# Linear-attention denominator: epsilon folded into the head sum, one fewer VectorE step on even tiles, and s_chain recounted

A Trainium2 kernel in raw Bass, reviewed for correctness before it was run.

## The reference

~~~python
import numpy as np
import jax
import jax.numpy as jnp
def _softmax(x, axis=-1):
    return jax.nn.softmax(x, axis=axis)
def _gelu(x):
    return jax.nn.gelu(x, approximate=True)
def _silu(x):
    return jax.nn.silu(x)
def _sigmoid(x):
    return jax.nn.sigmoid(x)
def _layernorm(x, axis=-1, eps=1e-05):
    m = jnp.mean(x, axis=axis, keepdims=True)
    v = jnp.var(x, axis=axis, keepdims=True)
    return (x - m) / jnp.sqrt(v + eps)
def _scatter_add(tgt, idx, src, axis=0):
    return tgt.at[idx].add(src)
def _segment_sum(src, seg, n):
    return jax.ops.segment_sum(src, seg, n)
kernel_name = 'mk_sandwich_d1_jaxref_r8_3201db'
def setup_inputs(seed: int=0):
    np.random.seed(seed)
    _w = jnp.asarray
    def _L0_attn_setup():
        import jax, jax.numpy as jnp
        import numpy as np
        NUM_HEADS = 16
        EMBED_DIM = 128
        def _linear_attention(x, Wq, bq, Wk, bk, Wv, bv, Wo, bo):
            B, S, D = x.shape
            H = NUM_HEADS
            hd = D // H
            v = (x @ Wv + bv).reshape(B, S, H, hd)
            q = (x @ Wq + bq).reshape(B, S, H, hd)
            k = (x @ Wk + bk).reshape(B, S, H, hd)
            q = jax.nn.elu(q) + 1.0
            k = jax.nn.elu(k) + 1.0
            qT = q.transpose(1, 0, 2, 3)
            kT = k.transpose(1, 0, 2, 3)
            vT = v.transpose(1, 0, 2, 3)
            s0 = jnp.zeros((B, H, hd, hd), dtype=x.dtype)
            z0 = jnp.zeros((B, H, hd), dtype=x.dtype)
            def step(carry, qkv):
                s, z = carry
                q_i, k_i, v_i = qkv
                s = s + jnp.einsum('bhd,bhm->bhdm', k_i, v_i)
                z = z + k_i
                qs = jnp.einsum('bhd,bhdm->bhm', q_i, s)
                qz = jnp.einsum('bhd,bhd->bh', q_i, z)[..., None]
                return ((s, z), qs / (qz + 1e-06))
            (_, _), values = jax.lax.scan(step, (s0, z0), (qT, kT, vT))
            values = values.transpose(1, 0, 2, 3).reshape(B, S, D)
            return values @ Wo + bo
        key = jax.random.key(seed)
        ks = jax.random.split(key, 6)
        B, S, D = (4, 256, EMBED_DIM)
        sc = 1.0 / np.sqrt(D)
        return {'x': jax.random.normal(ks[0], (B, S, D), dtype=jnp.float32), 'mask': jnp.ones((B, S), dtype=jnp.int32), 'Wq': jax.random.normal(ks[1], (D, D), dtype=jnp.float32) * sc, 'bq': jnp.zeros((D,), dtype=jnp.float32), 'Wk': jax.random.normal(ks[2], (D, D), dtype=jnp.float32) * sc, 'bk': jnp.zeros((D,), dtype=jnp.float32), 'Wv': jax.random.normal(ks[3], (D, D), dtype=jnp.float32) * sc, 'bv': jnp.zeros((D,), dtype=jnp.float32), 'Wo': jax.random.normal(ks[4], (D, D), dtype=jnp.float32) * sc, 'bo': jnp.zeros((D,), dtype=jnp.float32)}
    _L0_attn_in = _L0_attn_setup()
    def _L0_ffn_setup():
        import jax, jax.numpy as jnp
        import numpy as np
        E = 16
        H = 128
        F = 256
        TOP_K = 1
        B, S = (2, 128)
        key = jax.random.key(seed)
        ks = jax.random.split(key, 7)
        s = 0.02
        return {'hidden_states': jax.random.normal(ks[0], (B, S, H), jnp.float32), 'w_router': jax.random.normal(ks[1], (E, H), jnp.float32) * s, 'gate_up_proj': jax.random.normal(ks[2], (E, H, 2 * F), jnp.float32) * s, 'down_proj': jax.random.normal(ks[3], (E, F, H), jnp.float32) * s, 'w_gate': jax.random.normal(ks[4], (F, H), jnp.float32) * s, 'w_up': jax.random.normal(ks[5], (F, H), jnp.float32) * s, 'w_down': jax.random.normal(ks[6], (H, F), jnp.float32) * s}
    _L0_ffn_in = _L0_ffn_setup()
    _d = {'L0_attn_x': _L0_attn_in['x'], 'L0_attn_mask': _L0_attn_in['mask'], 'L0_attn_Wq': _L0_attn_in['Wq'], 'L0_attn_bq': _L0_attn_in['bq'], 'L0_attn_Wk': _L0_attn_in['Wk'], 'L0_attn_bk': _L0_attn_in['bk'], 'L0_attn_Wv': _L0_attn_in['Wv'], 'L0_attn_bv': _L0_attn_in['bv'], 'L0_attn_Wo': _L0_attn_in['Wo'], 'L0_attn_bo': _L0_attn_in['bo'], 'L0_ffn_w_router': _L0_ffn_in['w_router'], 'L0_ffn_gate_up_proj': _L0_ffn_in['gate_up_proj'], 'L0_ffn_down_proj': _L0_ffn_in['down_proj'], 'L0_ffn_w_gate': _L0_ffn_in['w_gate'], 'L0_ffn_w_up': _L0_ffn_in['w_up'], 'L0_ffn_w_down': _L0_ffn_in['w_down']}
    _x0 = _d['L0_attn_x']
    _d['L0_attn_x'] = jax.random.normal(jax.random.fold_in(jax.random.key(seed), 1), (16, 256, 128), dtype=_x0.dtype)
    del _x0
    return _d
def reference(L0_attn_x, L0_attn_mask, L0_attn_Wq, L0_attn_bq, L0_attn_Wk, L0_attn_bk, L0_attn_Wv, L0_attn_bv, L0_attn_Wo, L0_attn_bo, L0_ffn_w_router, L0_ffn_gate_up_proj, L0_ffn_down_proj, L0_ffn_w_gate, L0_ffn_w_up, L0_ffn_w_down):
    def _L0_attn_ref(x, mask, Wq, bq, Wk, bk, Wv, bv, Wo, bo):
        import jax, jax.numpy as jnp
        import numpy as np
        NUM_HEADS = 16
        EMBED_DIM = 128
        def _linear_attention(x, Wq, bq, Wk, bk, Wv, bv, Wo, bo):
            B, S, D = x.shape
            H = NUM_HEADS
            hd = D // H
            v = (x @ Wv + bv).reshape(B, S, H, hd)
            q = (x @ Wq + bq).reshape(B, S, H, hd)
            k = (x @ Wk + bk).reshape(B, S, H, hd)
            q = jax.nn.elu(q) + 1.0
            k = jax.nn.elu(k) + 1.0
            qT = q.transpose(1, 0, 2, 3)
            kT = k.transpose(1, 0, 2, 3)
            vT = v.transpose(1, 0, 2, 3)
            s0 = jnp.zeros((B, H, hd, hd), dtype=x.dtype)
            z0 = jnp.zeros((B, H, hd), dtype=x.dtype)
            def step(carry, qkv):
                s, z = carry
                q_i, k_i, v_i = qkv
                s = s + jnp.einsum('bhd,bhm->bhdm', k_i, v_i)
                z = z + k_i
                qs = jnp.einsum('bhd,bhdm->bhm', q_i, s)
                qz = jnp.einsum('bhd,bhd->bh', q_i, z)[..., None]
                return ((s, z), qs / (qz + 1e-06))
            (_, _), values = jax.lax.scan(step, (s0, z0), (qT, kT, vT))
            values = values.transpose(1, 0, 2, 3).reshape(B, S, D)
            return values @ Wo + bo
        return _linear_attention(x, Wq, bq, Wk, bk, Wv, bv, Wo, bo)
    def _L0_ffn_ref(hidden_states, w_router, gate_up_proj, down_proj, w_gate, w_up, w_down):
        import jax, jax.numpy as jnp
        import numpy as np
        E = 16
        H = 128
        F = 256
        TOP_K = 1
        B, S = (2, 128)
        b, s, h = hidden_states.shape
        x = hidden_states.reshape(-1, h)
        logits = x @ w_router.T
        _, top_idx = jax.lax.top_k(logits, TOP_K)
        mask = jax.nn.one_hot(top_idx, E, dtype=logits.dtype).sum(axis=1)
        scores = jax.nn.sigmoid(logits) * mask
        masked_inputs = scores.T[:, :, None] * x[None, :, :]
        gate_up = jnp.einsum('eth,ehf->etf', masked_inputs, gate_up_proj)
        gate, up = jnp.split(gate_up, 2, axis=-1)
        expert_out = jnp.einsum('etf,efh->eth', up * jax.nn.silu(gate), down_proj)
        shared = jax.nn.silu(x @ w_gate.T) * (x @ w_up.T) @ w_down.T
        out = shared + expert_out.sum(axis=0)
        return out.reshape(b, s, h)
    x = L0_attn_x
    x = x + _layernorm(_L0_attn_ref(_layernorm(x, axis=-1), L0_attn_mask, L0_attn_Wq, L0_attn_bq, L0_attn_Wk, L0_attn_bk, L0_attn_Wv, L0_attn_bv, L0_attn_Wo, L0_attn_bo), axis=-1)
    x = x + _layernorm(_L0_ffn_ref(_layernorm(x, axis=-1), L0_ffn_w_router, L0_ffn_gate_up_proj, L0_ffn_down_proj, L0_ffn_w_gate, L0_ffn_w_up, L0_ffn_w_down), axis=-1)
    return x
_drawn_inputs = setup_inputs
def setup_inputs(seed=0):
    import zlib
    import numpy as np
    out = dict(_drawn_inputs(seed))
    spreads = {'L0_attn_bq': (0.0, 0.4),
     'L0_attn_bk': (0.0, 0.464),
     'L0_attn_bv': (0.0, 0.1),
     'L0_attn_bo': (0.0, 0.1)}
    factors = {}
    for name, (base, spread) in spreads.items():
        noise = np.random.default_rng([zlib.crc32(name.encode()), seed]).standard_normal(out[name].shape)
        drawn = base * np.exp(spread * noise) if base else spread * noise
        out[name] = jnp.asarray(drawn.astype(out[name].dtype))
    for name, factor in factors.items():
        out[name] = (out[name] * factor).astype(out[name].dtype)
    return out
~~~

## The kernel before

This version passed the check below.

Parts that the change does not touch are left out, as marked.

~~~python
from contextlib import ExitStack
import concourse.bass as bass
from concourse import mybir
F32 = mybir.dt.float32
BF16 = mybir.dt.bfloat16
I32 = mybir.dt.int32
U32 = mybir.dt.uint32
ALU = mybir.AluOpType
ACT = mybir.ActivationFunctionType
AX = mybir.AxisListType.X
P = 128
EPS = 1e-5
EPS_DEN = 1e-6
RSQRT_MAGIC = float(0x5F3759DF)
def live(index, count):
    return not isinstance(index, int) or 0 <= index < count
def at_least(eng, sem, count):
    if not isinstance(count, int) or count > 0:
        eng.wait_ge(sem, count)
def run_steps(eng, body, first, lo, hi, last, unroll, ring):
    assert (hi - lo) % unroll == 0 and unroll % ring == 0
    for s in range(first, last):
# ... lines 23 to 40 left out
def rstd_steps(nc, series, st, width, scratch, rs, nm, raised=False):
# ... lines 42 to 69 left out
    if raised:
        yield series.done(tensor(t, mean2, rs, ALU.mult))
        series.wait()
        yield scalar(nm, t, -0.5, 1.0, ALU.mult, ALU.add)
    else:
        yield fused(out=nm, in0=mean2, scalar=-0.5, in1=rs, op0=ALU.mult, op1=ALU.mult)
RSTD_STEPS = 13
ALLOC_STEPS = 17
def finish(steps):
    for ins in steps:
        pass
    return ins
def build(nc, x, w_att, b_qkv, bo, w_ffn, gate_up, down, out):
    B, S, D = out.shape
    NH = 16
    HD = D // NH
    E = w_ffn.shape[1] % D
    F = gate_up.shape[1] // (2 * E)
    FC = F // P
    NTOK = B * S
    NT = NTOK // P
    TPB = S // P
    ST = (NTOK + E * (P - 1)) // P
    GT = 4
    NG = NT // GT
    QUADS = -(-ST // 4)
    GD = GT * D
    KVW = NH * HD * HD
    CW = D + NH
    assert D == P and TPB == 2 and NT % GT == 0
    RW = 2 * D + 4
    SCALE, SHIFT, TOKEN = 2 * D, 2 * D + 1, 2 * D + 2
    x_dram = x.rearrange("p (t d) -> p t d", d=D)
    out_rows = out.rearrange("b s d -> (b s) d")
    sorted_rows = nc.dram_tensor("sorted_rows", (ST * P, RW), F32, kind="Internal").ap()
    sorted_tiles = sorted_rows.rearrange("(j p) d -> p j d", p=P)
    cleared_rows = sorted_rows.rearrange("(p j) d -> p j d", p=P)
    with ExitStack() as ctx:
        def sb(name, shape, dt=F32):
            return ctx.enter_context(nc.sbuf_tensor(name, shape, dt))
        def sem(name):
            return ctx.enter_context(nc.semaphore(name))
# ... lines 112 to 120 left out
        row_index_less = sb("row_index_less", [P, 1])
        head_start = sb("head_start", [P, CW])
        in_head = sb("in_head", [P, CW])
        head_mask = sb("head_mask", [P, CW])
        wait_taker = sb("wait_taker", [P, 1])
        w_qkvo = sb("w_qkvo", [P, 4 * D])
# ... lines 127 to 141 left out
        rows = sb("rows", [P, ST, RW])
        stats = sb("stats", [P, NT, 6])
        rs1 = sb("rs1", [P, NT])
        nm1 = sb("nm1", [P, NT])
        scratch1 = sb("scratch1", [P, 4, NT])
        xn = sb("xn", [P, 2, D])
        xnT = sb("xnT", [P, 2, D])
        neg = sb("neg", [P, 2, 2 * D])
        ex = sb("ex", [P, 2, 2 * D])
        rl = sb("rl", [P, 2, 2 * D])
        qk = sb("qk", [P, 4, 2 * D])
        vv = sb("vv", [P, 2, CW])
        qT = sb("qT", [P, D])
        carry = sb("carry", [P, CW])
        kv = sb("kv", [P, 4, KVW])
        zq = sb("zq", [P, D])
        den = sb("den", [P, NH])
        rden = sb("rden", [P, NH])
        prod = sb("prod", [P, KVW])
        num = sb("num", [P, D])
        att = sb("att", [P, 2, D])
        attT = sb("attT", [P, D])
        rstd2 = sb("rstd2", [P, 2, GT * (NG + 1)])
        nmean2 = sb("nmean2", [P, 2, GT * (NG + 1)])
        stats2 = sb("stats2", [P, 2, GT, 6])
        scratch2 = sb("scratch2", [P, 4, 2, GT])
        ya = sb("ya", [P, 2, GD])
        xm = sb("xm", [P, 2, GD])
        xmT = sb("xmT", [P, 2, GD])
        silu_g = sb("silu_g", [P, FC, GD])
        hT = sb("hT", [P, FC, GD])
# ... lines 173 to 207 left out
        pair = [ctx.enter_context(nc.psum_tensor(f"banks{2 * i}", [P, 1024], F32)) for i in range(4)]
        bank = [pair[i // 2][:, 512 * (i % 2):512 * (i % 2 + 1)] for i in range(8)]
        CHUNKS = [(0, 4), (4, NT)]
        LOADS = [(0, 4), (4, 16), (16, NT)]
# ... lines 212 to 215 left out
        s_fold = sem("bias_less_mean_made")
        s_folded = sem("projection_folded")
        s_bias = sem("bias_loaded")
        s_w2 = sem("ffn_weights_loaded")
        s_wexp = sem("expert_weights_loaded")
        s_iota = sem("indices_written")
        s_const = sem("constants_written")
        s_zero = sem("zeros_written")
        s_cleared = sem("sorted_rows_cleared")
        s_setup = sem("setup_steps")
        s_bias_clear = sem("bias_rows_cleared")
        s_bias_part = sem("bias_parts_made")
        s_bias_left = sem("bias_left_made")
        s_mask_series = sem("mask_steps")
        s_bias_rows = sem("bias_rows_written")
        s_norm1 = sem("norm1_ready")
        s_xn = sem("xn_ready")
        s_xn_t = sem("xn_transposed")
        s_xnT = sem("xnT_ready")
        s_qkv = sem("qkv_projected")
        s_neg = sem("negative_parts_ready")
        s_elu = sem("elu_halves_ready")
        s_v = sem("v_ready")
        s_qk = sem("qk_ready")
        s_kv = sem("kv_ready")
        s_z = sem("z_summed")
        s_q_t = sem("q_transposed")
        s_qT = sem("qT_ready")
        s_carried = sem("carry_multiplied")
        s_s = sem("state_summed")
        s_chain = sem("attention_steps")
        s_recip = sem("denominator_inverted")
        s_att = sem("att_ready")
        s_att_t = sem("att_transposed")
# ... lines 250 to 281 left out
        s_xs = sem("xs_ready")
        s_xs_t = sem("xs_transposed")
        s_xsT = sem("xsT_ready")
        s_wn = sem("expert_weights_copied")
        s_gue = sem("expert_gate_up")
        s_silue = sem("expert_silu")
        s_he = sem("expert_h_ready")
        s_de = sem("expert_down")
        s_sum = sem("ffn_summed")
        s_stats3 = sem("ffn_stats_ready")
        s_series3 = sem("norm_steps3")
        s_yn = sem("ffn_normed")
        s_fin = sem("output_ready")
        s_fin_last = sem("last_outputs_ready")
        s_out = sem("output_stored")
        CH = 6
        Z_READ, S_READ = [2, 1], [3, 2]
        SN = RSTD_STEPS + 1
        EXTRA, MAINS_FROM = 2, 12
        SQ = RSTD_STEPS + 1
        NORM_STEPS = [4, 3, 2, 1]
        ADDED_BY_POOL = 4 * (QUADS - 2)
        ps_qkv = [bank[0], bank[1]]
        ps_s = [pair[1], pair[2]]
        ps_xT, ps_o = bank[6], bank[7]
        ps_t2, ps_r, ps_y2, ps_rank = bank[6], bank[0], bank[1], bank[7]
        ps_g, ps_u = [bank[2], bank[3]], [bank[4], bank[5]]
        ps_last = [ps_y2, ps_t2]
        ps_gue, ps_ye, ps_xs = [bank[2], bank[3]], [bank[0], bank[1]], bank[6]
        ps_turn, ps_idle = bank[5], bank[4]
        block = ctx.enter_context(nc.Block())
        @block.sync
        def _(sp):
# ... lines 315 to 334 left out
                    sp.sem_inc(s_loaded, 1)
                sp.dma_start(rows[:, j0:j1, :], sorted_tiles[:, j0:j1, :]).then_inc(s_quad[n % 4], 16)
            for n in range(len(pieces), len(pieces) + 4):
                sp.wait_ge(s_quad[n % 4], 16 * (n // 4))
                sp.sem_inc(s_loaded, 1)
        @block.gpsimd
        def _(pool):
            whole = dict(allow_small_or_imprecise_dtypes=True)
            nc.gpsimd.iota(col_index[:], [[1, P]], 0, 0, **whole).then_inc(s_iota, 1)
            nc.gpsimd.iota(row_index[:], [[0, 1]], 0, 1, **whole).then_inc(s_iota, 1)
            nc.gpsimd.iota(row_index_less[:], [[0, 1]], 1 - HD, 1, **whole)
            nc.gpsimd.iota(head_start[:, 0:D].rearrange("p (h d) -> p h d", h=NH), [[HD, NH], [0, HD]], 0, 0, **whole)
            nc.gpsimd.iota(head_start[:, D:CW], [[HD, NH]], 0, 0, **whole).then_inc(s_iota, 1)
            nc.gpsimd.iota(row_start[:], [[0, 1]], 0, P, **whole).then_inc(s_iota, 1)
            nc.gpsimd.memset(bias_rows[:], 0.0).then_inc(s_bias_clear, 1)
            nc.gpsimd.memset(rows[:, NT:ST, :], 0.0).then_inc(s_zero, 1)
            nc.gpsimd.iota(rows[:, 0:NT, TOKEN], [[-P, NT]], NTOK, -1, **whole)
            nc.gpsimd.memset(rows[:, 0:NT, TOKEN + 1], 0.0)
            def step1(t, u):
                pool.wait_ge(s_elu, 2 * (t + 1))
                at_least(pool, s_att, t - 3)
                nc.gpsimd.tensor_tensor(qk[:, u, :], ex[:, u % 2, :], rl[:, u % 2, :], ALU.add).then_inc(s_qk, 1)
                pool.wait_ge(s_qk, t + 1)
                pool.wait_ge(s_v, t + 1)
                at_least(pool, s_s, t - 2)
                k = qk[:, u, D:2 * D].rearrange("p (h o d) -> p h o d", h=NH, o=1).to_broadcast([P, NH, HD, HD])
                v = vv[:, u % 2, 0:D].rearrange("p (h m o) -> p h m o", h=NH, o=1).to_broadcast([P, NH, HD, HD])
                nc.gpsimd.tensor_tensor(kv[:, u, :].rearrange("p (h m d) -> p h m d", h=NH, m=HD),
                                        k, v, ALU.mult).then_inc(s_kv, 1)
            run_steps(pool, step1, 0, 4, 28, NT, 8, 4)
            for g in range(NG):
                u = g % 2
                own = slice(GT * g, GT * (g + 1))
                pool.wait_ge(s_tanh, g + 1)
                nc.gpsimd.tensor_scalar(score[:, u, :], half_tanh[:], 0.5, 0.5,
                                        ALU.mult, ALU.add).then_inc(s_score, 1)
                pool.wait_ge(s_score, g + 1)
                pos = slice(GT * (g + 1), GT * (g + 2))
                nc.gpsimd.tensor_tensor(rows[:, own, SCALE], rstd2[:, 0, pos], score[:, u, :],
                                        ALU.mult).then_inc(s_scale, 1)
                nc.gpsimd.tensor_tensor(rows[:, own, SHIFT], nmean2[:, 0, pos], score[:, u, :],
                                        ALU.mult).then_inc(s_scale, 1)
                pool.wait_ge(s_scale, 2 * g + 2)
# ... lines 378 to 381 left out
                for t in range(GT * g, GT * (g + 1)):
                    if g == NG - 1:
                        pool.wait_ge(s_sh_out, g + 1 + (t - GT * g) // 2)
                    nc.gpsimd.indirect_dma_start(
                        out=sorted_rows, out_offset=bass.IndirectOffsetOnAxis(ap=slot_i[:, t:t + 1], axis=0),
                        in_=rows[:, t, :], in_offset=None).then_inc(s_scattered, 16)
                    if g == NG - 1:
                        pool.sem_inc(s_last_scatters, 1)
            for j in range(ST + 1):
                if j < ADDED_BY_POOL:
                    r = flat(rows[:, j:j + 1, 0:D])
                    pool.wait_ge(s_yn, j + 1)
                    nc.gpsimd.tensor_tensor(r, r, yn[:, j % 4, :], ALU.add).then_inc(s_fin, 1)
                if j > 0:
                    if j <= ADDED_BY_POOL:
                        pool.wait_ge(s_fin, j)
                    else:
                        pool.wait_ge(s_fin_last, j - ADDED_BY_POOL)
                    nc.gpsimd.indirect_dma_start(
                        out=out_rows, out_offset=bass.IndirectOffsetOnAxis(ap=token_i[:, j - 1:j], axis=0),
                        in_=rows[:, j - 1, 0:D], in_offset=None,
                        bounds_check=NTOK - 1, oob_is_err=False).then_inc(s_out, 16)
            pool.wait_ge(s_out, 16 * ST)
        @block.scalar
        def _(act):
            act.dma_start(b_row[:], b_qkv).then_inc(s_b, 16)
            act.dma_start(bias[:], bo.rearrange("(o d) -> o d", o=1).to_broadcast([P, D])).then_inc(s_bias, 16)
            def bias_row(n):
                if n:
                    act.wait_ge(s_bias_left, n)
                nc.scalar.copy(bias_part[:, n, :], (bias_left if n else bias)[:]).then_inc(s_bias_part, 1)
                act.wait_ge(s_bias_part, n + 1)
                row = slice(32 * n, 32 * n + 1)
# ... lines 415 to 418 left out
            def step1(t, u):
                if live(t + 4, NT):
                    at = t + 4
                    act.wait_ge(s_norm1, len(CHUNKS) if not isinstance(t, int) else
                                1 + max(c for c, (t0, _) in enumerate(CHUNKS) if t0 <= at))
                    at_least(act, s_xn_t, t + 3)
                    nc.scalar.activation(xn[:, u % 2, :], flat(rows[:, tiles(at), 0:D]), ACT.Identity,
                                         bias=nm1[:, tiles(at)], scale=rs1[:, tiles(at)]).then_inc(s_xn, 1)
                if live(t + 3, NT):
                    act.wait_ge(s_xn_t, t + 4)
                    at_least(act, s_qkv, t + 2)
                    if u % 2 and live(t, NT):
                        act.wait_ge(s_q_t, t + 1)
                    nc.scalar.copy(xnT[:, (u + 3) % 2, :], ps_xT[:, 0:D]).then_inc(s_xnT, 1)
                if t in (-2, 0):
                    bias_row(1 if t else 2)
                if u % 2 and live(t, NT):
                    act.wait_ge(s_q_t, t + 1)
                    at_least(act, s_carried, t - 1)
                    nc.scalar.copy(qT[:], ps_xT[:, D:2 * D]).then_inc(s_qT, 2)
                if live(t - 2, NT):
                    act.wait_ge(s_att_t, t - 1)
                    at_least(act, s_y, t - 2)
                    nc.scalar.copy(attT[:], ps_o[:, 0:D]).then_inc(s_attT, 1)
                if live(t + 2, NT):
                    act.wait_ge(s_qkv, t + 3)
                    at_least(act, s_qk, t + 1)
                    nc.scalar.activation(neg[:, u % 2, :], ps_qkv[u % 2][:, 0:2 * D], ACT.Relu, scale=-1.0).then_inc(s_neg, 1)
                    nc.scalar.activation(rl[:, u % 2, :], ps_qkv[u % 2][:, 0:2 * D], ACT.Relu).then_inc(s_elu, 1)
                    act.wait_ge(s_neg, t + 3)
                    nc.scalar.activation(ex[:, u % 2, :], neg[:, u % 2, :], ACT.Exp, scale=-1.0).then_inc(s_elu, 1)
                    at_least(act, s_kv, t + 1)
                    nc.scalar.copy(vv[:, u % 2, 0:D], ps_qkv[u % 2][:, 2 * D:3 * D]).then_inc(s_v, 1)
                if live(t - 2, NT):
                    act.wait_ge(s_y, t - 1)
# ... lines 454 to 507 left out
            def step3(q, u, parity):
                j = 4 * q + u
                if live(j + 4, ST):
                    e = act.value_load(tile_expert[0:1, tiles(j + 4)], min_val=0, max_val=E - 1)
                    if u == 0:
                        act.wait_ge(s_loaded, q + 3 if q >= 0 else 1)
                    elif j == -3:
                        act.wait_ge(s_loaded, 2)
# ... lines 516 to 532 left out
        def _(dve):
            setup = Series(dve, s_setup, 0)
            dve.wait_ge(s_iota, 2)
            nc.vector.tensor_scalar(ident[:], col_index[:], row_index[:], None, ALU.is_equal).then_inc(s_const, 1)
            nc.vector.memset(mean_row[:], 1.0 / D)
            nc.vector.memset(neg_mean[:], -1.0 / D).then_inc(s_mean, 1)
# ... lines 539 to 541 left out
            def norm_chunk(c, series):
                r = slice(*CHUNKS[c])
                return rstd_steps(nc, series, [stats[:, r, n] for n in range(6)], D,
                                  [scratch1[:, n, r] for n in range(4)], rs1[:, r], nm1[:, r], raised=True)
            def constant_steps(series):
                yield nc.vector.memset(ones_bf[:], 1.0).then_inc(s_const, 1)
                yield nc.vector.tensor_scalar(upto[:], col_index[:], row_index[:], None, ALU.is_ge).then_inc(s_const, 1)
                yield nc.vector.memset(vv[:, :, D:CW], 1.0).then_inc(s_const, 1)
                yield nc.vector.tensor_scalar(before_bf[:], col_index[:], row_index[:], None,
                                              ALU.is_gt).then_inc(s_const, 1)
                yield nc.vector.tensor_scalar(from_last[:], col_index[:, 0:E], -1.0, float(E),
                                              ALU.mult, ALU.add).then_inc(s_const, 1)
                yield nc.vector.memset(ones[:, 0:E], 1.0)
                dve.wait_ge(s_iota, 3)
                yield nc.vector.tensor_scalar(in_head[:], head_start[:], row_index_less[:], None, ALU.is_ge)
                yield series.done(nc.vector.tensor_scalar(head_mask[:], head_start[:], row_index[:], None, ALU.is_le))
                series.wait()
                yield series.done(nc.vector.tensor_tensor(head_mask[:], head_mask[:], in_head[:], ALU.mult))
# ... lines 560 to 566 left out
            def left_of_bias(n):
                dve.wait_ge(s_bias_part, n + 1)
                if n:
                    dve.wait_ge(s_bias_left, n)
                nc.vector.tensor_tensor(bias_left[:], (bias_left if n else bias)[:], bias_part[:, n, :],
                                        ALU.subtract).then_inc(s_bias_left, 1)
            dve.wait_ge(s_x[0], 16)
            setup.done(finish(stats_of(*CHUNKS[0])))
            for ins in norm_chunk(0, setup):
                last = ins
                next(constants, None)
            last.then_inc(s_norm1, 1)
            dve.wait_ge(s_fold, 1)
            nc.vector.tensor_tensor(w_qkv, w_qkv, ps_s[0][:, 0:3 * D], ALU.add).then_inc(s_folded, 1)
            dve.wait_ge(s_x[1], 16)
            finish(stats_of(*LOADS[1]))
            left_of_bias(0)
            dve.wait_ge(s_x[2], 16)
            setup.done(finish(stats_of(*LOADS[2])))
            finish(norm_chunk(1, setup)).then_inc(s_norm1, 1)
            left_of_bias(1)
            def step1(t, u, others=iter(()), between=3):
                def other(count=between):
                    for _ in range(count):
                        next(others, None)
                multiplied = S_READ[u % 2]
                if live(t, NT):
                    dve.wait_ge(s_z, t + 1)
                    nc.vector.tensor_tensor(zq[:], ps_qkv[u % 2][:, 3 * D:4 * D], qk[:, u, 0:D],
                                            ALU.mult).then_inc(s_chain, 1)
                    other()
                if u % 2 == 0 and live(t, NT):
                    nc.vector.tensor_tensor(carry[:], ps_qkv[0][:, 0:CW], head_mask[:], ALU.mult).then_inc(s_chain, 1)
                    other()
                if live(t - 1, NT):
                    dve.wait_ge(s_chain, CH * (t - 1) + S_READ[1 - u % 2] + 3)
                    nc.vector.reciprocal(rden[:], rden[:]).then_inc(s_recip, 1)
                    other()
                if live(t, NT):
                    dve.wait_ge(s_s, t + 1)
                    nc.vector.tensor_tensor(
                        prod[:].rearrange("p (h m d) -> p h m d", h=NH, m=HD),
                        ps_s[u % 2][:].rearrange("p (h m d) -> p h m d", h=NH, m=HD),
                        qk[:, u, 0:D].rearrange("p (h o d) -> p h o d", h=NH, o=1).to_broadcast([P, NH, HD, HD]),
                        ALU.mult).then_inc(s_chain, 1)
                    other()
                if live(t - 1, NT):
                    dve.wait_ge(s_recip, t)
                    dve.wait_ge(s_chain, CH * t)
                    at_least(dve, s_att_t, t - 2)
                    nc.vector.tensor_tensor(att[:, 1 - u % 2, :].rearrange("p (h m) -> p h m", h=NH),
                                            num[:].rearrange("p (h m) -> p h m", h=NH),
                                            rden[:].rearrange("p (h o) -> p h o", o=1).to_broadcast([P, NH, HD]),
                                            ALU.mult).then_inc(s_att, 1)
                    other()
                if live(t, NT):
                    dve.wait_ge(s_chain, CH * t + Z_READ[u % 2])
                    nc.vector.tensor_reduce(den[:], zq[:].rearrange("p (h d) -> p h d", h=NH), AX,
                                            ALU.add).then_inc(s_chain, 1)
                    other()
                    dve.wait_ge(s_chain, CH * t + multiplied)
                    at_least(dve, s_att, t)
                    nc.vector.tensor_reduce(num[:], prod[:].rearrange("p (n d) -> p n d", d=HD), AX,
                                            ALU.add).then_inc(s_chain, 1)
                    other()
                    dve.wait_ge(s_chain, CH * t + multiplied + 1)
                    if u % 2 == 0:
                        nc.vector.tensor_scalar(rden[:], den[:], EPS_DEN, None, ALU.add).then_inc(s_chain, 1)
                        other()
                    else:
                        dve.wait_ge(s_carried, t + 1)
                        nc.vector.scalar_tensor_tensor(out=rden[:], in0=den[:], scalar=EPS_DEN,
                                                       in1=ps_xT[:, 3 * D:2 * D + CW],
                                                       op0=ALU.add, op1=ALU.add).then_inc(s_chain, 1)
                        other()
                        dve.wait_ge(s_chain, CH * t + multiplied + 2)
                        nc.vector.tensor_tensor(num[:], num[:], ps_xT[:, 2 * D:3 * D], ALU.add).then_inc(s_chain, 1)
                        other()
                other(99)
            def slot_steps(g, u):
                dve.wait_ge(s_rank, g + 1)
                last, now = 1 - u, u
                sr = Series(dve, s_alloc, ALLOC_STEPS * g)
                tensor, scalar, fused = nc.vector.tensor_tensor, nc.vector.tensor_scalar, nc.vector.scalar_tensor_tensor
                def wide(ap):
                    return ap.rearrange("p (o e) -> p o e", o=1).to_broadcast([P, GT, E])
                ranks = ps_rank[:, 0:GT * E].rearrange("p (t e) -> p t e", e=E)
                totals = ps_rank[:, GT * E:(GT + 1) * E]
                yield sr.done(tensor(taken[:, now, :], taken[:, last, :], totals, ALU.add))
                yield sr.done(tensor(room_left[:], room[:, last, :], taken[:, last, :], ALU.subtract))
                yield sr.done(tensor(shift_taken[:], shift[:, last, :], taken[:, last, :], ALU.add))
# ... lines 658 to 668 left out
                ends = flat(all_ends[:, tiles(g + 1), :])
                yield sr.done(scalar(ends, given[:], flat(all_ends[:, tiles(g), E - 1:E]), None, ALU.add))
                sr.wait()
                yield sr.done(tensor(shift_new[:], ends, room[:, now, :], ALU.subtract))
# ... lines 673 to 683 left out
                sr.wait()
                yield sr.done(nc.vector.tensor_reduce(slot[:], slot_of[:], AX, ALU.add))
                sr.wait()
                yield nc.vector.tensor_copy(slot_i[:, tiles(GT * g, GT)], slot[:]).then_inc(s_slot, 1)
            def h_and_choice_steps(s, u):
                logits = ps_r[:, 0:GT * E].rearrange("p (k e) -> p k e", e=E)
                def h(f):
                    dve.wait_ge(s_silu, 2 * s + 1 + f)
                    at_least(dve, s_sh, s)
                    return nc.vector.tensor_tensor(hT[:, f, :], silu_g[:, f, :], ps_u[f][:], ALU.mult).then_inc(s_h, 1)
                routed_first = s >= NG - 2
                yield h(0)
                dve.wait_ge(s_logit, s + 1)
                yield nc.vector.tensor_reduce(top[:, u, :], logits, AX, ALU.max).then_inc(s_top, 1)
                if not routed_first:
                    yield h(1)
# ... lines 700 to 707 left out
                dve.wait_ge(s_route, 3 * s + 2)
                yield nc.vector.tensor_reduce(first_top[:], is_top[:], AX, ALU.max).then_inc(s_route, 1)
                dve.wait_ge(s_route, 3 * s + 3)
                yield nc.vector.tensor_tensor(
# ... lines 712 to 716 left out
            def prepare_steps(s, u):
                norm = Series(dve, s_series2, SN * (s + 3))
                if isinstance(s, int) and s <= 0:
                    dve.wait_ge(s_y_out, NT if s == 0 else GT * (s + 4))
                if live(s + 3, NG):
                    for k in range(GT):
# ... lines 723 to 750 left out
            def step2(s, u):
                slots = slot_steps(s - 1, 1 - u) if live(s - 1, NG) else iter(())
                mains = h_and_choice_steps(s, u) if live(s, NG) else iter(())
                for n, ins in enumerate(prepare_steps(s, u)):
                    for _ in range(EXTRA if n == GT - 1 else 1):
                        next(slots, None)
                    if n >= MAINS_FROM and (n - MAINS_FROM) % 2 == 0:
                        next(mains, None)
                for ins in slots:
                    pass
# ... lines 761 to 771 left out
            dve.wait_ge(s_iota, 4)
            setup.done(nc.vector.tensor_scalar(flat(passed[:]), flat(all_ends[:, 1:, :]), row_start[:], None, ALU.is_le))
            setup.wait()
            nc.vector.tensor_reduce(tile_rank[:], flat(passed[:]), AX, ALU.add).then_inc(s_tile_rank, 1)
            dve.wait_ge(s_tile_row, 1)
            setup.done(nc.vector.tensor_copy(tile_expert[:], ps_turn[0:1, 0:P]))
            setup.wait()
            nc.vector.tensor_scalar(tile_expert[:], tile_expert[:], E - 1, None, ALU.bitwise_and).then_inc(s_experts, 1)
            norms3 = {}
            def step3(q, u, parity):
                j = 4 * q + u
                def norm_step(count=1):
                    for _ in range(count):
                        next(norms3["steps"], None)
                if u == 0 and live(q - 1, QUADS):
                    n = min(4, ST - 4 * (q - 1)) if isinstance(q, int) else 4
                    norm = Series(dve, s_series3, SQ * (q - 1))
                    norms3["n"] = n
# ... lines 790 to 792 left out
                if live(j - 8, ST):
# ... lines 794 to 796 left out
                    if live(j - 12, ST):
                        dve.wait_ge(s_fin, min(j - 11, ADDED_BY_POOL) if isinstance(j, int) else j - 11)
                    nc.vector.tensor_scalar(yn[:, u, :], flat(rows[:, i, D:2 * D]), rstd3[:, parity, u:u + 1],
                                            nmean3[:, parity, u:u + 1], ALU.mult, ALU.add).then_inc(s_yn, 1)
                if u:
                    norm_step()
                at_least(dve, s_sum, min(j, ST) if isinstance(j, int) else j)
                if live(j + 2, ST):
                    dve.wait_ge(s_silue, j + 3)
# ... lines 806 to 825 left out
            def norm_quad(q, n, norm, parity):
                dve.wait_ge(s_stats3, min(4 * q, ST) if isinstance(q, int) else 4 * q)
                for ins in rstd_steps(nc, norm, [stats3[:, 0:n, k] for k in range(6)], D,
                                      [scratch3[:, k, 0:n] for k in range(4)], rstd3[:, parity, 0:n],
# ... lines 830 to 838 left out
        def _(pe):
            def step1(t, u):
                odd = u % 2
                if live(t, NT):
                    pe.wait_ge(s_qk, t + 1)
                    pe.wait_ge(s_v, t + 1)
                    if isinstance(t, int) and t == 0:
                        pe.wait_ge(s_const, 4)
                    ins = nc.tensor.matmul(ps_qkv[u % 2][:, 3 * D:4 * D], upto[:], qk[:, u, D:2 * D],
                                           start=True, stop=True)
                    if not odd:
                        ins = nc.tensor.matmul(ps_qkv[0][:, 0:CW], qk[:, u, D:2 * D], vv[:, 0, :],
                                               start=True, stop=True)
                    ins.then_inc(s_z, 1)
                    pe.wait_ge(s_kv, t + 1)
                    at_least(pe, s_chain, CH * (t - 2) + S_READ[odd])
                    for half in range(2):
                        cols = slice(half * 512, (half + 1) * 512)
                        ins = nc.tensor.matmul(ps_s[u % 2][:, cols], upto[:], kv[:, u, cols], start=True, stop=True)
                    ins.then_inc(s_s, 1)
                if not odd and live(t - 1, NT):
                    pe.wait_ge(s_chain, CH * t)
                if live(t + 3, NT):
                    pe.wait_ge(s_xn, t + 4)
                    at_least(pe, s_xnT, t + 3)
                    nc.tensor.transpose(ps_xT[:, 0:D], xn[:, (u + 3) % 2, :], ident[:]).then_inc(s_xn_t, 1)
                if odd and live(t, NT):
                    nc.tensor.transpose(ps_xT[:, D:2 * D], qk[:, u, 0:D], ident[:]).then_inc(s_q_t, 2)
                if live(t - 2, NT):
                    pe.wait_ge(s_att, t - 1)
                    at_least(pe, s_y_out, t - 2)
                    nc.tensor.transpose(ps_o[:, 0:D], att[:, u % 2, :], ident[:]).then_inc(s_att_t, 1)
                if live(t + 2, NT):
                    pe.wait_ge(s_xnT, t + 3)
                    if isinstance(t, int) and t == -2:
                        pe.wait_ge(s_folded, 1)
                    at_least(pe, s_chain, CH * t + Z_READ[odd])
                    nc.tensor.matmul(ps_qkv[u % 2][:, 0:3 * D], xnT[:, u % 2, :], w_qkv,
                                     start=True, stop=True).then_inc(s_qkv, 1)
                if live(t - 2, NT):
                    pe.wait_ge(s_attT, t - 1)
                    if t == 2:
                        pe.wait_ge(s_const, 2)
                        pe.wait_ge(s_bias_rows, 3)
                    nc.tensor.matmul(ps_o[:, D:2 * D], ones_bf[:], bias_rows[:],
                                     start=True, stop=False)
                    nc.tensor.matmul(ps_o[:, D:2 * D], attT[:], w_o, start=False, stop=True).then_inc(s_y, 1)
                if odd and live(t, NT):
                    pe.wait_ge(s_qT, t + 1)
                    pe.wait_ge(s_chain, CH * (t - 1) + Z_READ[0])
                    nc.tensor.matmul(ps_xT[:, 2 * D:2 * D + CW], qT[:], carry[:], start=True, stop=True
                                     ).then_inc(s_carried, 2)
            pe.wait_ge(s_mean, 1)
            pe.wait_ge(s_b, 16)
            nc.tensor.matmul(ps_s[0][:, 0:3 * D], mean_row[:], b_row[:], start=True, stop=False)
            pe.wait_ge(s_w, 16)
            nc.tensor.matmul(ps_s[0][:, 0:3 * D], neg_mean[:], w_qkv, start=False, stop=True).then_inc(s_fold, 1)
            pe.wait_ge(s_const, 1)
            run_steps(pe, step1, -3, 4, 28, NT + 2, 8, 4)
            def step2(s, u):
                def gate_up_of(f):
                    if live(s, NG):
                        at_least(pe, s_h, 2 * s - 1 + f)
                        nc.tensor.matmul(ps_g[f][:], w_g[:, f * P:(f + 1) * P], xmT[:, u % 2, :],
                                         start=True, stop=True)
# ... lines 904 to 936 left out
                if live(s, NG):
                    pe.wait_ge(s_h, 2 * s + 2)
                    at_least(pe, s_sh_out, s)
                    for k in range(GT):
                        for f in range(FC):
                            if s < NG - 1:
                                into = ps_y2[:, k * D:(k + 1) * D]
                            else:
                                into = ps_last[k // 2][:, (k % 2) * D:(k % 2 + 1) * D]
                            ins = nc.tensor.matmul(into, hT[:, f, k * P:(k + 1) * P], w_d[:, f, :],
                                                   start=f == 0, stop=f == FC - 1)
                        if k == GT - 1 or (s == NG - 1 and k == 1):
                            ins.then_inc(s_sh, 1)
                if live(s, NG) and s < NG - 2:
                    rank()
            pe.wait_ge(s_w2, 16)
            pe.wait_ge(s_const, 7)
            pe.wait_ge(s_xnT, NT)
            pe.wait_ge(s_chain, CH * NT)
            step2(-1, 1)
            pe.wait_ge(s_chain, CH * NT)
            pe.wait_ge(s_y_out, NT)
            for g in range(NG):
                step2(g, g % 2)
            pe.wait_ge(s_tile_rank, 1)
            nc.tensor.matmul(ps_turn[0:1, 0:P], tile_rank[:], ident[:], start=True, stop=True).then_inc(s_tile_row, 1)
            for n in range(GT + 2):
                if 0 < n <= GT:
                    pe.wait_ge(s_last_scatters, n)
                elif n > GT:
                    pe.wait_ge(s_scattered, 16 * NT)
                for _ in range(1 if 0 < n <= GT else 2):
                    nc.tensor.matmul(ps_idle[:], ident[:], w_g_u[:, 0:4 * P], start=True, stop=True)
            def step3(q, u, parity):
                j = 4 * q + u
                if live(j, ST):
# ... lines 973 to 997 left out
_INS = ["x", "w_att", "b_qkv", "bo", "w_ffn", "gate_up", "down"]
def kernel(**inputs):
# ... lines 1000 to 1004 left out
    D = x_shape[-1]
    def by_row(w):
        return np.swapaxes(w.reshape(-1, P, w.shape[-1]), 0, 1).reshape(P, -1)
    laid = {
        "x": by_row(given["L0_attn_x"].reshape(-1, D)),
        "w_att": np.concatenate([given["L0_attn_Wq"], given["L0_attn_Wk"], given["L0_attn_Wv"], given["L0_attn_Wo"]],
                                axis=1),
        "b_qkv": np.concatenate([given["L0_attn_bq"], given["L0_attn_bk"], given["L0_attn_bv"]])[None, :],
        "bo": given["L0_attn_bo"],
        "w_ffn": np.concatenate([given["L0_ffn_w_gate"].T, given["L0_ffn_w_up"].T, by_row(given["L0_ffn_w_down"].T),
# ... lines 1015 to 1020 left out
    for name in _INS:
        a = np.ascontiguousarray(laid[name])
        arrays[f"in_{name}"] = a
        args.append(nc.dram_tensor(f"in_{name}", a.shape, mybir.dt.from_np(a.dtype), kind="ExternalInput").ap())
    out = nc.dram_tensor("out_0", x_shape, F32, kind="ExternalOutput").ap()
    build(nc, *args, out)
    r = run_bass_kernel_spmd(nc, [arrays], core_ids=[0])
    return r.results[0]["out_0"]
~~~

## The change

The change drops the separate VectorE instruction that added EPS_DEN to the denominator on even tiles. `zq` gains a ninth column per head, preset to EPS_DEN by GpSimd, so the reduction into `den` already includes the epsilon. Even tiles take the reciprocal straight from `den`, and odd tiles add the carried part with a plain `tensor_tensor`. `zq` becomes two buffers, and `steps_before(t)` replaces `CH * t` because even tiles now make five chain steps and odd tiles six.

~~~diff
--- before.py
+++ after.py
@@ -153,9 +153,9 @@
         vv = sb("vv", [P, 2, CW])
         qT = sb("qT", [P, D])
         carry = sb("carry", [P, CW])
         kv = sb("kv", [P, 4, KVW])
-        zq = sb("zq", [P, D])
+        zq = sb("zq", [P, 2, NH, HD + 1])
         den = sb("den", [P, NH])
         rden = sb("rden", [P, NH])
         prod = sb("prod", [P, KVW])
         num = sb("num", [P, D])
@@ -227,8 +227,9 @@
         s_bias_part = sem("bias_parts_made")
         s_bias_left = sem("bias_left_made")
         s_mask_series = sem("mask_steps")
         s_bias_rows = sem("bias_rows_written")
+        s_eps = sem("denominator_eps_written")
         s_norm1 = sem("norm1_ready")
         s_xn = sem("xn_ready")
         s_xn_t = sem("xn_transposed")
         s_xnT = sem("xnT_ready")
@@ -293,9 +294,10 @@
         s_yn = sem("ffn_normed")
         s_fin = sem("output_ready")
         s_fin_last = sem("last_outputs_ready")
         s_out = sem("output_stored")
-        CH = 6
+        def steps_before(t):
+            return 11 * (t // 2) + 5 * (t % 2)
         Z_READ, S_READ = [2, 1], [3, 2]
         SN = RSTD_STEPS + 1
         EXTRA, MAINS_FROM = 2, 12
         SQ = RSTD_STEPS + 1
@@ -346,8 +348,9 @@
             nc.gpsimd.iota(head_start[:, 0:D].rearrange("p (h d) -> p h d", h=NH), [[HD, NH], [0, HD]], 0, 0, **whole)
             nc.gpsimd.iota(head_start[:, D:CW], [[HD, NH]], 0, 0, **whole).then_inc(s_iota, 1)
             nc.gpsimd.iota(row_start[:], [[0, 1]], 0, P, **whole).then_inc(s_iota, 1)
             nc.gpsimd.memset(bias_rows[:], 0.0).then_inc(s_bias_clear, 1)
+            nc.gpsimd.memset(zq[:, :, :, HD:HD + 1], EPS_DEN).then_inc(s_eps, 1)
             nc.gpsimd.memset(rows[:, NT:ST, :], 0.0).then_inc(s_zero, 1)
             nc.gpsimd.iota(rows[:, 0:NT, TOKEN], [[-P, NT]], NTOK, -1, **whole)
             nc.gpsimd.memset(rows[:, 0:NT, TOKEN + 1], 0.0)
             def step1(t, u):
@@ -591,17 +594,19 @@
                         next(others, None)
                 multiplied = S_READ[u % 2]
                 if live(t, NT):
                     dve.wait_ge(s_z, t + 1)
-                    nc.vector.tensor_tensor(zq[:], ps_qkv[u % 2][:, 3 * D:4 * D], qk[:, u, 0:D],
+                    nc.vector.tensor_tensor(zq[:, u % 2, :, 0:HD],
+                                            ps_qkv[u % 2][:, 3 * D:4 * D].rearrange("p (h d) -> p h d", h=NH),
+                                            qk[:, u, 0:D].rearrange("p (h d) -> p h d", h=NH),
                                             ALU.mult).then_inc(s_chain, 1)
                     other()
                 if u % 2 == 0 and live(t, NT):
                     nc.vector.tensor_tensor(carry[:], ps_qkv[0][:, 0:CW], head_mask[:], ALU.mult).then_inc(s_chain, 1)
                     other()
                 if live(t - 1, NT):
-                    dve.wait_ge(s_chain, CH * (t - 1) + S_READ[1 - u % 2] + 3)
-                    nc.vector.reciprocal(rden[:], rden[:]).then_inc(s_recip, 1)
+                    dve.wait_ge(s_chain, steps_before(t - 1) + (4 if u % 2 else 5))
+                    nc.vector.reciprocal(rden[:], (den if u % 2 else rden)[:]).then_inc(s_recip, 1)
                     other()
                 if live(t, NT):
                     dve.wait_ge(s_s, t + 1)
                     nc.vector.tensor_tensor(
@@ -611,36 +616,33 @@
                         ALU.mult).then_inc(s_chain, 1)
                     other()
                 if live(t - 1, NT):
                     dve.wait_ge(s_recip, t)
-                    dve.wait_ge(s_chain, CH * t)
+                    dve.wait_ge(s_chain, steps_before(t))
                     at_least(dve, s_att_t, t - 2)
                     nc.vector.tensor_tensor(att[:, 1 - u % 2, :].rearrange("p (h m) -> p h m", h=NH),
                                             num[:].rearrange("p (h m) -> p h m", h=NH),
                                             rden[:].rearrange("p (h o) -> p h o", o=1).to_broadcast([P, NH, HD]),
                                             ALU.mult).then_inc(s_att, 1)
                     other()
                 if live(t, NT):
-                    dve.wait_ge(s_chain, CH * t + Z_READ[u % 2])
-                    nc.vector.tensor_reduce(den[:], zq[:].rearrange("p (h d) -> p h d", h=NH), AX,
+                    dve.wait_ge(s_chain, steps_before(t) + Z_READ[u % 2])
+                    if t == 0:
+                        dve.wait_ge(s_eps, 1)
+                    nc.vector.tensor_reduce(den[:], zq[:, u % 2, :, :], AX,
                                             ALU.add).then_inc(s_chain, 1)
                     other()
-                    dve.wait_ge(s_chain, CH * t + multiplied)
+                    dve.wait_ge(s_chain, steps_before(t) + multiplied)
                     at_least(dve, s_att, t)
                     nc.vector.tensor_reduce(num[:], prod[:].rearrange("p (n d) -> p n d", d=HD), AX,
                                             ALU.add).then_inc(s_chain, 1)
                     other()
-                    dve.wait_ge(s_chain, CH * t + multiplied + 1)
-                    if u % 2 == 0:
-                        nc.vector.tensor_scalar(rden[:], den[:], EPS_DEN, None, ALU.add).then_inc(s_chain, 1)
+                    if u % 2:
+                        dve.wait_ge(s_chain, steps_before(t) + multiplied + 1)
+                        dve.wait_ge(s_carried, t + 1)
+                        nc.vector.tensor_tensor(rden[:], ps_xT[:, 3 * D:2 * D + CW], den[:], ALU.add).then_inc(s_chain, 1)
                         other()
-                    else:
-                        dve.wait_ge(s_carried, t + 1)
-                        nc.vector.scalar_tensor_tensor(out=rden[:], in0=den[:], scalar=EPS_DEN,
-                                                       in1=ps_xT[:, 3 * D:2 * D + CW],
-                                                       op0=ALU.add, op1=ALU.add).then_inc(s_chain, 1)
-                        other()
-                        dve.wait_ge(s_chain, CH * t + multiplied + 2)
+                        dve.wait_ge(s_chain, steps_before(t) + multiplied + 2)
                         nc.vector.tensor_tensor(num[:], num[:], ps_xT[:, 2 * D:3 * D], ALU.add).then_inc(s_chain, 1)
                         other()
                 other(99)
             def slot_steps(g, u):
@@ -850,15 +852,15 @@
                         ins = nc.tensor.matmul(ps_qkv[0][:, 0:CW], qk[:, u, D:2 * D], vv[:, 0, :],
                                                start=True, stop=True)
                     ins.then_inc(s_z, 1)
                     pe.wait_ge(s_kv, t + 1)
-                    at_least(pe, s_chain, CH * (t - 2) + S_READ[odd])
+                    at_least(pe, s_chain, steps_before(t - 2) + S_READ[odd])
                     for half in range(2):
                         cols = slice(half * 512, (half + 1) * 512)
                         ins = nc.tensor.matmul(ps_s[u % 2][:, cols], upto[:], kv[:, u, cols], start=True, stop=True)
                     ins.then_inc(s_s, 1)
                 if not odd and live(t - 1, NT):
-                    pe.wait_ge(s_chain, CH * t)
+                    pe.wait_ge(s_chain, steps_before(t))
                 if live(t + 3, NT):
                     pe.wait_ge(s_xn, t + 4)
                     at_least(pe, s_xnT, t + 3)
                     nc.tensor.transpose(ps_xT[:, 0:D], xn[:, (u + 3) % 2, :], ident[:]).then_inc(s_xn_t, 1)
@@ -871,9 +873,9 @@
                 if live(t + 2, NT):
                     pe.wait_ge(s_xnT, t + 3)
                     if isinstance(t, int) and t == -2:
                         pe.wait_ge(s_folded, 1)
-                    at_least(pe, s_chain, CH * t + Z_READ[odd])
+                    at_least(pe, s_chain, steps_before(t) + Z_READ[odd])
                     nc.tensor.matmul(ps_qkv[u % 2][:, 0:3 * D], xnT[:, u % 2, :], w_qkv,
                                      start=True, stop=True).then_inc(s_qkv, 1)
                 if live(t - 2, NT):
                     pe.wait_ge(s_attT, t - 1)
@@ -884,9 +886,9 @@
                                      start=True, stop=False)
                     nc.tensor.matmul(ps_o[:, D:2 * D], attT[:], w_o, start=False, stop=True).then_inc(s_y, 1)
                 if odd and live(t, NT):
                     pe.wait_ge(s_qT, t + 1)
-                    pe.wait_ge(s_chain, CH * (t - 1) + Z_READ[0])
+                    pe.wait_ge(s_chain, steps_before(t - 1) + Z_READ[0])
                     nc.tensor.matmul(ps_xT[:, 2 * D:2 * D + CW], qT[:], carry[:], start=True, stop=True
                                      ).then_inc(s_carried, 2)
             pe.wait_ge(s_mean, 1)
             pe.wait_ge(s_b, 16)
@@ -951,11 +953,11 @@
                     rank()
             pe.wait_ge(s_w2, 16)
             pe.wait_ge(s_const, 7)
             pe.wait_ge(s_xnT, NT)
-            pe.wait_ge(s_chain, CH * NT)
+            pe.wait_ge(s_chain, steps_before(NT))
             step2(-1, 1)
-            pe.wait_ge(s_chain, CH * NT)
+            pe.wait_ge(s_chain, steps_before(NT))
             pe.wait_ge(s_y_out, NT)
             for g in range(NG):
                 step2(g, g % 2)
             pe.wait_ge(s_tile_rank, 1)
~~~

## The check

The check is the build for the chip, then a run in the instruction-level simulator with its race detector on. The run must end, and the outputs must be finite and agree with the reference within bounds. The ways it can end:

A. it passes
B. a data race: two accesses to the same memory (SBUF, PSUM or DRAM) that nothing orders, a PSUM bank conflict among them
C. a semaphore race: a wait that different increments can meet, or an increment or clear that is not ordered with a wait and can change what the wait sees
D. deadlock or hang: instructions wait on each other for ever, whether the build finds the cycle, the simulator stops, or the run times out
E. NaN or inf turns up in an output or on the way
F. wrong values: finite, but they differ from the reference by more than the check allows
G. a read of memory that was never written or still holds another tile's data, or an access out of bounds
H. the build refuses the kernel: no space, an operand or instruction that the hardware rules do not allow, or a check of the builder such as low-precision accumulation
I. the chip stops the program with an error

## The review, before the run

**Chain counts.**
- Even tile: zq 1, carry 2, prod 3, den 4, num 5.
- Odd tile: zq 1, prod 2, den 3, num 4, rden 5, num-add 6.
- `11 * (t // 2) + 5 * (t % 2)` matches this. With NT = 32 the total is 176, which equals `steps_before(NT)`, so the final PE waits can be met.
- For t = -2 and -1 the formula gives -11 and -6. With Z_READ or S_READ added these stay negative, so `at_least` skips them.
- `run_steps` calls the body from a Python `for s in range(first, last)`, so `t` is a Python int and `//` and `%` are plain integer arithmetic. The old code only multiplied and added. This is no build risk.

**PE waits.**
- `steps_before(t - 2) + S_READ[odd]` still means prod(t-2) has left `ps_s`.
- `steps_before(t) + Z_READ[odd]` covers the zq and carry reads of `ps_qkv`.
- `steps_before(t - 1) + Z_READ[0]` covers the carry write.
- The even-tile wait `steps_before(t)` covers the odd tile's last read of `ps_xT`.
- All of these are safe.

**`zq`.** zq(t) rewrites the half that den(t-2) read, and that den has been waited on by then. Without two halves, zq(t) for odd t would overwrite what den(t-1) may still read. The epsilon column is written once for both halves. `dve.wait_ge(s_eps, 1)` stands before the first reduction, and the DVE writes touch only `0:HD`. There is no uninitialised read.

**`den` and `rden`.** For odd t the reciprocal waits for `steps_before(t - 1) + 4`, which is den(t-1). den(t) is written after `dve.wait_ge(s_recip, t)`, so that read is finished. The old readers of `rden` are covered by `at_least(dve, s_att, t - 1)` in the preceding step. For even t, +5 is the odd tile's rden. Safe.

**`num`.** att(t-1) waits for `steps_before(t)`. num(t) waits for `s_att` ≥ t. Safe.

**`prod`, the place that deserves the least trust.** It is a single buffer. num(t-1) reads it, and prod(t) rewrites it in the next step.
- In the old code the reciprocal in between waited for `CH * (t - 1) + S_READ[1 - u % 2] + 3`. For odd t that is +6, past num at +5, so it also protected `prod`.
- The new wait is +4, and num(t-1) is +5. Take t = 1: num(0) brings s_chain to 5. DVE then waits for `s_z` ≥ 2 and issues zq(1), waits for s_chain ≥ 4 and issues reciprocal, waits for `s_s` ≥ 2 and writes `prod`. The wait for 5, `steps_before(t)`, comes only afterwards, before att.
- Nothing arrives by another route. PE's state matmul for t has seen at most `steps_before(t - 1) + 2`, and `s_kv`, `s_qk` and `s_v` do not depend on num(t-1).
- This recurs on every odd tile up to t = 29. On even t the +5 wait does cover num at +4.

Only VectorE program order separates the read from the write. The kernel does not rely on that elsewhere: `at_least(dve, s_att, t)` guards `num` against a reader on the same engine, and doubling `zq` serves the same purpose. The Trainium skill's programming-model page says same-engine waits are often required. A detector that orders an engine's instructions only by semaphores reports num(t-1) against prod(t). If it accepts in-order read-then-write on one engine, the kernel passes.

**Numerics and shapes.** Adding 1e-6 inside the sum differs only by rounding. Views `[P, 16, 8]` and `[P, 16, 9]` match their operands. The odd-tile `tensor_tensor` has one PSUM input. `zq` grows by 640 bytes per partition, and one semaphore is added.

Chances: A 24%, B 64%, C 2%, D 2%, E 1%, F 1%, G 1%, H 5%, I 0%.

Forecast: B.

## The result

The version failed with a data race.

~~~text
RaceCondition: Single-core race (core 0)
WRITE(prod) without proper synchronization with prior op READ(prod) which is DVE instruction #86, but this WRITE is only synchronized with DVE instructions through #85.
Prior Instruction I-2916 : DVE TensorReduce wait:S[attention_steps]>=3 out=[dt.float32@num_set:[[128, 128], [1, 128]]] in=[dt.float32@prod_set:[[1024, 128], [8, 128], [1, 8]]] op=AluOpType.add axis=AxisListType.X  update:S[attention_steps]++1
Current Instruction I-2922 : DVE TensorTensor wait:S[state_summed]>=2 out=[dt.float32@prod_set:[[1024, 128], [1, 1024]]] in=[dt.float32@banks4_set:[[1024, 128], [1, 1024]], dt.float32@qk_set+256:[[1024, 128], [8, 16], [0, 8], [1, 8]]] op=AluOpType.mult  update:S[attention_steps]++1
~~~

## The repair

A later version passed the same check. Against the failing version:

~~~diff
--- before.py
+++ after.py
@@ -151,19 +151,19 @@
         rl = sb("rl", [P, 2, 2 * D])
         qk = sb("qk", [P, 4, 2 * D])
         vv = sb("vv", [P, 2, CW])
         qT = sb("qT", [P, D])
         carry = sb("carry", [P, CW])
         kv = sb("kv", [P, 4, KVW])
         zq = sb("zq", [P, 2, NH, HD + 1])
         den = sb("den", [P, NH])
         rden = sb("rden", [P, NH])
-        prod = sb("prod", [P, KVW])
+        prod = sb("prod", [P, 2, KVW])
         num = sb("num", [P, D])
         att = sb("att", [P, 2, D])
         attT = sb("attT", [P, D])
         rstd2 = sb("rstd2", [P, 2, GT * (NG + 1)])
         nmean2 = sb("nmean2", [P, 2, GT * (NG + 1)])
         stats2 = sb("stats2", [P, 2, GT, 6])
         scratch2 = sb("scratch2", [P, 4, 2, GT])
         ya = sb("ya", [P, 2, GD])
         xm = sb("xm", [P, 2, GD])
@@ -604,19 +604,19 @@
                     nc.vector.tensor_tensor(carry[:], ps_qkv[0][:, 0:CW], head_mask[:], ALU.mult).then_inc(s_chain, 1)
                     other()
                 if live(t - 1, NT):
                     dve.wait_ge(s_chain, steps_before(t - 1) + (4 if u % 2 else 5))
                     nc.vector.reciprocal(rden[:], (den if u % 2 else rden)[:]).then_inc(s_recip, 1)
                     other()
                 if live(t, NT):
                     dve.wait_ge(s_s, t + 1)
                     nc.vector.tensor_tensor(
-                        prod[:].rearrange("p (h m d) -> p h m d", h=NH, m=HD),
+                        prod[:, u % 2, :].rearrange("p (h m d) -> p h m d", h=NH, m=HD),
                         ps_s[u % 2][:].rearrange("p (h m d) -> p h m d", h=NH, m=HD),
                         qk[:, u, 0:D].rearrange("p (h o d) -> p h o d", h=NH, o=1).to_broadcast([P, NH, HD, HD]),
                         ALU.mult).then_inc(s_chain, 1)
                     other()
                 if live(t - 1, NT):
                     dve.wait_ge(s_recip, t)
                     dve.wait_ge(s_chain, steps_before(t))
                     at_least(dve, s_att_t, t - 2)
                     nc.vector.tensor_tensor(att[:, 1 - u % 2, :].rearrange("p (h m) -> p h m", h=NH),
@@ -627,19 +627,19 @@
                 if live(t, NT):
                     dve.wait_ge(s_chain, steps_before(t) + Z_READ[u % 2])
                     if t == 0:
                         dve.wait_ge(s_eps, 1)
                     nc.vector.tensor_reduce(den[:], zq[:, u % 2, :, :], AX,
                                             ALU.add).then_inc(s_chain, 1)
                     other()
                     dve.wait_ge(s_chain, steps_before(t) + multiplied)
                     at_least(dve, s_att, t)
-                    nc.vector.tensor_reduce(num[:], prod[:].rearrange("p (n d) -> p n d", d=HD), AX,
+                    nc.vector.tensor_reduce(num[:], prod[:, u % 2, :].rearrange("p (n d) -> p n d", d=HD), AX,
                                             ALU.add).then_inc(s_chain, 1)
                     other()
                     if u % 2:
                         dve.wait_ge(s_chain, steps_before(t) + multiplied + 1)
                         dve.wait_ge(s_carried, t + 1)
                         nc.vector.tensor_tensor(rden[:], ps_xT[:, 3 * D:2 * D + CW], den[:], ALU.add).then_inc(s_chain, 1)
                         other()
                         dve.wait_ge(s_chain, steps_before(t) + multiplied + 2)
                         nc.vector.tensor_tensor(num[:], num[:], ps_xT[:, 2 * D:3 * D], ALU.add).then_inc(s_chain, 1)
~~~

## Which parts matter

Each of these was run through the same check:

- only the part of the repair at lines 160 to 160 (from `prod = sb("prod", [P, KVW])`) of the failing version: was refused by the build ("ValueError: Input dims and shape must have the same length. input_dims = [["p"], ["h", "m", "d"]], input_shape = [128, 2, 1024] /   line 535, in build: @block.vector /   line 765, in _: run_steps(dve, step1, 0, 4, 28, 28, 8, 4)")
- only the part of the repair at lines 613 to 613 (from `prod[:].rearrange("p (h m d) -> p h m d", h=NH, m=HD),`) of the failing version: was refused by the build ("IndexError: too many indices for AP: access pattern is 2-dimensional, but 3 were indexed /   line 535, in build: @block.vector /   line 765, in _: run_steps(dve, step1, 0, 4, 28, 28, 8, 4)")
- only the part of the repair at lines 636 to 636 (from `nc.vector.tensor_reduce(num[:], prod[:].rearrange("p (n d) -> p n d", `) of the failing version: was refused by the build ("IndexError: too many indices for AP: access pattern is 2-dimensional, but 3 were indexed /   line 535, in build: @block.vector /   line 765, in _: run_steps(dve, step1, 0, 4, 28, 28, 8, 4)")
- the repair without its part at lines 160 to 160 (from `prod = sb("prod", [P, KVW])`) of the failing version: was refused by the build ("IndexError: too many indices for AP: access pattern is 2-dimensional, but 3 were indexed /   line 535, in build: @block.vector /   line 765, in _: run_steps(dve, step1, 0, 4, 28, 28, 8, 4)")
- the repair without its part at lines 613 to 613 (from `prod[:].rearrange("p (h m d) -> p h m d", h=NH, m=HD),`) of the failing version: was refused by the build ("ValueError: Input dims and shape must have the same length. input_dims = [["p"], ["h", "m", "d"]], input_shape = [128, 2, 1024] /   line 535, in build: @block.vector /   line 765, in _: run_steps(dve, step1, 0, 4, 28, 28, 8, 4)")
- the repair without its part at lines 636 to 636 (from `nc.vector.tensor_reduce(num[:], prod[:].rearrange("p (n d) -> p n d", `) of the failing version: was refused by the build ("ValueError: Input dims and shape must have the same length. input_dims = [["p"], ["n", "d"]], input_shape = [128, 2, 1024] /   line 535, in build: @block.vector /   line 765, in _: run_steps(dve, step1, 0, 4, 28, 28, 8, 4)")

## Why

**The fault.** `prod` is a single buffer, `prod = sb("prod", [P, KVW])`. In step t the multiply writes it and the reduction into `num` reads it. In step t+1 the next multiply overwrites it. Both are VectorE instructions, so this is a write after a read on one engine. Before the change, a wait meant for another buffer ordered the two.

**How the change lost the order.** In the old even tile, `s_chain` counted zq 1, carry 2, prod 3, den 4, num 5, rden 6. The next (odd) step, before its reciprocal, waited for `CH * (t - 1) + S_READ[1 - u % 2] + 3`, which is the previous tile's +6. That wait was for `rden`, but 6 lies past num at 5, so it also showed that the read of `prod` was finished.

The new code has no rden step in an even tile, and the reciprocal reads `den` directly. Its wait became `steps_before(t - 1) + (4 if u % 2 else 5)`. For odd t that is +4, which is den, the reciprocal's true input. It stops one short of num at +5.

**The message, counted out.**
- The prior instruction waits for `attention_steps` >= 3. That is `steps_before(0) + S_READ[0]` = 0 + 3, so it is num of t = 0. Its own increment takes the count to 5.
- The current instruction waits for `state_summed` >= 2, which is t + 1 with t = 1, so it is the multiply of t = 1.
- Between them VectorE waited only for `s_z`, for `s_chain` >= 4 and for `s_s` >= 2. The value 4 proves den of t = 0, which fits "only synchronized with DVE instructions through #85", while num is #86.
- The wait for 5, `dve.wait_ge(s_chain, steps_before(t))`, stands after the multiply, in front of `att`.
- `s_s` brings nothing newer. By then PE's largest `s_chain` wait is 2, the one in step 0 before the next projection; in step 1 the count is -6 + 2, which `at_least` skips.

By the same arithmetic the gap recurs on every odd t up to 29. On even t the wait is +5 of an odd tile, whose num is +4, so `prod` is covered. The tool reported only the first pair.

**The repair.** `prod` becomes `[P, 2, KVW]`, and the multiply and the reduction both use `prod[:, u % 2, :]`. The multiply of t now overwrites only what num of t-2 read. Step t-1 has already waited for `steps_before(t - 1)` in front of its `att`, and that count includes every chain step of tile t-2. The order is therefore real, carried by an existing wait. This cures the race and does not merely silence the check. The reciprocal's +4 wait stays as it was and is correct for `den`.

The three edited lines are one indivisible change. Each one alone, and the repair without any one of them, is refused by the build over the number of dimensions. Those runs show that the pieces belong together, but they do not rank them. The repair leaves `zq`, `s_eps`, `steps_before` and the PE waits alone, so none of these had to change.

**What is not settled.** A smaller cure should be to keep one buffer and wait for +5 in both parities, which puts num before the reciprocal. It cannot deadlock, since num precedes that wait in VectorE's own order. Not run. No timing is shown, so which of the two is faster is open.

## On a chip

Harm on a chip is not shown. The Trainium skill's page "VectorE: DVE Perf Modes" measures stale data for a same-engine read after a write with no wait and says one intervening VectorE instruction removes it; here the pair is a write after a read, and zq(1) and the reciprocal stand between num(0) and prod(1) in the code. The checker objects because no semaphore orders the pair, and nothing shown measures this case on silicon.

## The review in hindsight

The review was right, in letter and in place. The deciding step was to ask what the old reciprocal wait had protected besides its own operand: "For odd t that is +6, past num at +5, so it also protected `prod`", followed by "The new wait is +4, and num(t-1) is +5". It then walked t = 1 to the same pair of instructions that the tool printed, and it closed the route through PE's `s_s`.

Two supports were weaker than the counting. "The kernel does not rely on that elsewhere" is a claim about a kernel with many lines left out, and the evidence the review cites for it is the guard on `num` and the doubling of `zq`. The general remark that same-engine waits are often required does not say whether a write after a read needs one, so it could not decide between A and B; the 24% kept for A reflects that. `//` and `%` in `steps_before` work on a Python int `t`, and the repaired version passed with `steps_before` unchanged.

## What to carry to other kernels

When a change removes an instruction or lowers a wait count, list every buffer that the old count covered, not only the operand the wait was written for. Here the new count was exact for `den` and one short for `prod`. Check a single buffer that one engine reads in one trip and rewrites in the next for a wait that covers the read: program order alone did not satisfy this detector. Work each parity separately when the steps per trip differ, because one parity can stay covered while the other is not.
